# A change to a kernel

A Trainium2 kernel in Tile for eight cores. Each change is traced through the code before it is run; then its result is given, and at the end why.

## The inputs

From the reference program:

~~~python
kernel_name = 'mk_adj_preln_d1_adj_r2_415518'
_drawn_inputs = setup_float32
def setup_float32(seed: int=0):
    np.random.seed(seed)
    _w = jnp.asarray
    def _rec_inputs():
        import jax
        import jax.numpy as jnp
        _gk = jax.random.key(0)
        x = -0.0005207 + 1.001 * jax.random.normal(jax.random.fold_in(_gk, 1), (8192, 256), jnp.float32)
        _a = jax.random.bernoulli(jax.random.fold_in(_gk, 2), 0.000976562, (8192, 8192))
        _a = jnp.logical_or(_a, jnp.eye(8192, dtype=bool))
        _af = _a.astype(jnp.float32)
        _af = _af * jax.random.uniform(jax.random.fold_in(_gk, 3), (8192, 8192), jnp.float32, 0.05, 1)
        adj = _af
        return (x, adj)
    x, adj = _rec_inputs()
    def _L0_gnn_setup():
        import jax, jax.numpy as jnp
        import numpy as np
        N = 2048
        IN_F = 256
        OUT_F = 256
        key = jax.random.key(0)
        k1, k2, k3, k4 = jax.random.split(key, 4)
        x = jax.random.normal(k1, (N, IN_F), dtype=jnp.float32)
        adj = jax.random.uniform(k2, (N, N), dtype=jnp.float32)
        bound = 1.0 / np.sqrt(IN_F)
        W = jax.random.uniform(k3, (OUT_F, IN_F), minval=-bound, maxval=bound, dtype=jnp.float32)
        b = jax.random.uniform(k4, (OUT_F,), minval=-bound, maxval=bound, dtype=jnp.float32)
        return {'x': x, 'adj': adj, 'W': W, 'b': b}
    _L0_gnn_all = _L0_gnn_setup()
    _L0_gnn_in = {k: v for k, v in _L0_gnn_all.items() if k in ('W', 'b')}
    del _L0_gnn_all
    return {'x': x, 'adj': adj, 'L0_gnn_W': _L0_gnn_in['W'], 'L0_gnn_b': _L0_gnn_in['b']}
def setup_float32(seed=0):
    import zlib
    import numpy as np
    out = dict(_drawn_inputs(seed))
    spreads = {}
    factors = {}
    for name, (base, spread) in spreads.items():
        noise = np.random.default_rng([zlib.crc32(name.encode()), seed]).standard_normal(out[name].shape)
        drawn = base * np.exp(spread * noise) if base else spread * noise
        out[name] = jnp.asarray(drawn.astype(out[name].dtype))
    for name, factor in factors.items():
        out[name] = (out[name] * factor).astype(out[name].dtype)
    return out
def setup_inputs():
    return {k: jnp.asarray(v).astype(jnp.bfloat16) for k, v in setup_float32(0).items()}
~~~

## The kernel

This version passes the check below.

~~~python
import concourse.tile as tile
from concourse import mybir
from concourse.libnrt import (
    CoreAddress,
    get_dma_mask_from_physical,
    logical_to_physical_core_id,
)
from concourse.masks import make_identity
BF = mybir.dt.bfloat16
F32 = mybir.dt.float32
U32 = mybir.dt.uint32
ACT = mybir.ActivationFunctionType
ALU = mybir.AluOpType
ENG = mybir.EngineType
GROUP = [list(range(8))]
EPS = 1e-5
STEPS = 8
BUDGET = [0, 16, 32, 48, 56, 56, 56, 36]
def input_shard_spec():
    eight = ("core_a", "core_b", "hbm")
    return {"x": (eight, None), "adj": (eight, None)}
def route_to_rank0(arm):
    logical = arm.logical - arm.logical % 8
    phys = logical_to_physical_core_id(logical, arm.node_id_4)
    to = CoreAddress.from_physical(phys)
    return to.pnc, to.rid, get_dma_mask_from_physical(arm.pa.phys, phys)
def kernel(tc, ins, outs):
    nc = tc.nc
    x, adj, W, b = ins["x"], ins["adj"], ins["L0_gnn_W"], ins["L0_gnn_b"]
    out = outs[0]
    adj_v = adj.rearrange("(m bb x e) (c a w) -> bb e a x m c w", m=4, bb=4, x=32, e=2, c=8, a=4)
    x_v = x.rearrange("(m bb x e) f -> m x bb (e f)", m=4, bb=4, x=32, e=2)
    out_v = out.rearrange("(c m bb x e) f -> bb e m x c f", c=8, m=4, bb=4, x=32, e=2)
    with (
        tc.sbuf_pool(name="const", bufs=1) as cp,
        tc.sbuf_pool(name="work", bufs=2) as wp,
        tc.sbuf_pool(name="stage", bufs=2) as sp,
        tc.sbuf_pool(name="tpool", bufs=20) as tp,
        tc.psum_pool(name="acc", bufs=1) as pacc,
        tc.psum_pool(name="pmisc", bufs=1) as pm,
    ):
        ident = cp.tile([128, 128], BF, name="ident")
        identf = cp.tile([128, 128], F32, name="identf")
        ind = cp.tile([128, 4, 32], F32, name="ind")
        qmask = cp.tile([128, 4], F32, name="qmask")
        wsb = cp.tile([128, 2, 256], BF, name="wsb")
        wT = cp.tile([128, 2, 256], BF, name="wT")
        bsb = cp.tile([128, 256], BF, name="bsb")
        xt = cp.tile([128, STEPS, 256], BF, name="xt")
        xb = cp.tile([128, STEPS, 256], F32, name="xb")
        dcol = cp.tile([128, STEPS], F32, name="dcol")
        st = cp.tile([128, STEPS, 6], F32, name="st")
        mv = cp.tile([128, STEPS, 2], F32, name="mv")
        rstd = cp.tile([128, STEPS], F32, name="rstd")
        nmr = cp.tile([128, STEPS], F32, name="nmr")
        mhalf = cp.tile([128, STEPS], F32, name="mhalf")
        G = [cp.tile([128, 8, 256], BF, name=f"G{k}") for k in range(STEPS)]
        R = [cp.tile([128, 8, 256], BF, name=f"R{k}") for k in range(STEPS)]
        po = [pacc.tile([128, 2, 256], F32, name=f"po{i}") for i in range(4)]
        stage, T, todo, started = {}, {}, [], set()
        left = {i: 64 for i in range(STEPS)}
        hT, hw = {}, {}
        def load(k, ms=range(4)):
            if k not in stage:
                stage[k] = sp.tile([128, 4, 8, 256], BF, name="A")
            src = adj_v[k // 2, k % 2]
            for m in ms:
                for a in range(4):
                    nc.sync.dma_start(out=stage[k][32 * a : 32 * a + 32, m], in_=src[a][:, m])
        def norm_a(k):
            h = wp.tile([128, 256], BF, name="h")
            nc.scalar.activation(
                h[:], xt[:, k, :], ACT.Relu, bias=nmr[:, k : k + 1], scale=rstd[:, k : k + 1]
            )
            ph = pm.tile([128, 2, 128], BF, name="pt", bufs=2)
            for fh in range(2):
                nc.tensor.transpose(ph[:, fh, :], h[:, 128 * fh : 128 * fh + 128], ident[:])
            hT[k] = wp.tile([128, 2, 128], BF, name="hT")
            nc.vector.tensor_copy(hT[k][:], ph[:])
        def norm_b(k):
            hw[k] = pm.tile([128, 256], F32, name="pw")
            for fh in range(2):
                nc.tensor.matmul(
                    hw[k][:], lhsT=hT[k][:, fh, :], rhs=wT[:, fh, :], start=(fh == 0), stop=(fh == 1)
                )
        def pe_block(i, s, c):
            bb, e = s // 2, s % 2
            bank, half = i // 2, i % 2
            left[i] -= 1
            lhsT = T[i, bb][:].bitcast(BF).rearrange("p c m (x e) -> p c e (m x)", e=2)
            nc.tensor.matmul(
                po[bank][:, half, :],
                lhsT=lhsT[:, c, e, :],
                rhs=G[s][:, c, :],
                start=bank not in started,
                stop=left[i] == 0,
                skip_group_check=True,
            )
            started.add(bank)
        def run(n):
            for _ in range(min(n, len(todo))):
                pe_block(*todo.pop(0))
        order = tc.manual_schedule(engines={ENG.PE, ENG.SP, ENG.DVE, ENG.Activation})
        with (
            tc.collective(
                replica_groups=GROUP, shared_outs=[t[:] for t in G + R], sems=2 * STEPS
            ) as cc,
            order,
        ):
            load(0, [0])
            for m in range(4):
                nc.sync.dma_start(
                    out=xt[32 * m : 32 * m + 32].rearrange("p (bb e) f -> p bb (e f)", e=2), in_=x_v[m]
                )
            nc.sync.dma_start(out=wsb[:], in_=W.rearrange("(h p) f -> p h f", p=128))
            load(0, [1, 2, 3])
            nc.sync.dma_start(out=bsb[:], in_=b[:].partition_broadcast(128))
            nc.gpsimd.memset(mhalf[:], -0.5)
            make_identity(nc, ident[:])
            make_identity(nc, identf[:])
            nc.vector.reduce_sum(
                ind[:, 0, :], identf[:].rearrange("p (a y) -> p y a", a=4), axis=mybir.AxisListType.X
            )
            for a in range(1, 4):
                nc.vector.tensor_copy(ind[:, a, :], ind[:, 0, :])
            nc.vector.reduce_sum(
                qmask[:], identf[:].rearrange("p (a y) -> p a y", a=4), axis=mybir.AxisListType.X
            )
            for k in range(STEPS):
                nc.vector.bn_stats(st[:, k, :], xt[:, k, :])
                nc.vector.bn_aggr(mv[:, k, :], st[:, k, :])
                if k in (0, STEPS - 1):
                    s = slice(0, 1) if k == 0 else slice(1, STEPS)
                    n = s.stop - s.start
                    nc.vector.tensor_scalar(rstd[:, s], mv[:, s, 1], EPS, None, op0=ALU.add)
                    nc.gpsimd.tensor_tensor(
                        out=rstd[:, s], in0=rstd[:, s], in1=mhalf[:, :n], op=ALU.pow
                    )
            for s in (slice(0, 1), slice(1, STEPS)):
                nc.vector.scalar_tensor_tensor(
                    out=nmr[:, s], in0=mv[:, s, 0], scalar=-1.0, in1=rstd[:, s],
                    op0=ALU.mult, op1=ALU.mult,
                )
            for fh in range(2):
                pw = pm.tile([128, 2, 128], BF, name="pt", bufs=2)
                for oh in range(2):
                    nc.tensor.transpose(pw[:, oh, :], wsb[:, oh, 128 * fh : 128 * fh + 128], ident[:])
                nc.scalar.copy(wT[:, fh, :], pw[:].rearrange("p a c -> p (a c)"))
            for k in range(STEPS):
                A = stage.pop(k)
                flat = A[:].rearrange("p m c w -> p m (c w)")
                if k + 1 < STEPS:
                    load(k + 1)
                rs = wp.tile([128, 4], F32, name="rs")
                if k == 0:
                    nc.scalar.activation(
                        flat[:, 0], flat[:, 0], ACT.Copy, accum_out=rs[:, 0:1]
                    )
                norm_a(k)
                for m in range(1 if k == 0 else 0, 3):
                    nc.scalar.activation(
                        flat[:, m], flat[:, m], ACT.Copy, accum_out=rs[:, m : m + 1]
                    )
                norm_b(k)
                nc.gpsimd.tensor_tensor(out=xb[:, k, :], in0=xt[:, k, :], in1=bsb[:], op=ALU.add)
                nc.vector.tensor_scalar(
                    flat[:, 3], flat[:, 3], 1.0, 0.0, op0=ALU.mult, op1=ALU.add,
                    accum_out=rs[:, 3:4],
                )
                pd = pm.tile([128, 4], F32, name="pd")
                nc.tensor.matmul(
                    pd[:], lhsT=ind[:].rearrange("p a y -> p (a y)"), rhs=rs[:], start=True, stop=True
                )
                Au = A[:].rearrange("p m c w -> p (m c w)").bitcast(U32).rearrange(
                    "p (m c bb x) -> p m c bb x", m=4, c=8, bb=4
                )
                def flip(bb):
                    t = tp.tile([128, 8, 4, 32], U32, name="T")
                    T[k, bb] = t
                    nc.vector.transpose(
                        out=t[:].rearrange("p c m x -> p m c x"), in_=Au[:, :, :, bb, :]
                    )
                flip(0)
                deg = wp.tile([128, 1], F32, name="deg")
                dj = wp.tile([128, 4], F32, name="dj")
                nc.vector.scalar_tensor_tensor(
                    out=dj[:], in0=pd[:], scalar=1.0, in1=qmask[:], op0=ALU.add, op1=ALU.mult,
                    accum_out=deg[:],
                )
                d = dcol[:, k : k + 1]
                nc.gpsimd.tensor_tensor(out=d, in0=deg[:], in1=mhalf[:, 0:1], op=ALU.pow)
                flip(1)
                g = wp.tile([128, 256], BF, name="g", bufs=3)
                nc.vector.tensor_scalar(g[:], hw[k][:], d, None, op0=ALU.mult)
                cc.remote_dma_broadcast_einops(
                    G[k][:], g[:], remote_sem=cc.sems[k], repeat="R p f -> S p R f"
                )
                cc.wait_inc(cc.sems[k], 16, acquire=[G[k][:]])
                flip(2)
                flip(3)
                nc.vector.scalar_tensor_tensor(
                    out=xb[:, k, :], in0=g[:], scalar=d, in1=xb[:, k, :], op0=ALU.mult, op1=ALU.add
                )
                if k > 0:
                    todo += [(i, k - 1, c) for i in range(k) for c in range(8)]
                    todo += [(k, s, c) for s in range(k) for c in range(8)]
                    todo.sort()
                run(BUDGET[k])
            todo += [(i, STEPS - 1, c) for i in range(STEPS) for c in range(8)]
            todo.sort()
            for i in range(STEPS):
                while todo and todo[0][0] == i:
                    pe_block(*todo.pop(0))
                nc.vector.scalar_tensor_tensor(
                    out=R[i][:, 0, :], in0=po[i // 2][:, i % 2, :], scalar=dcol[:, i : i + 1],
                    in1=xb[:, i, :], op0=ALU.mult, op1=ALU.add,
                )
            for arm in tc.SwitchCoreId([ENG.Pool, ENG.SP]):
                rank = arm.logical % 8
                pid, rid, mask = route_to_rank0(arm)
                for i in range(STEPS):
                    sem = cc.sems[STEPS + i]
                    if rank:
                        cc.remote_dma(
                            R[i][:, rank, :], R[i][:, 0, :], remote_sem=sem,
                            pid=pid, routing_id=rid, dma_engine_mask=mask,
                        )
                        continue
                    cc.wait_inc(sem, 3 * 16 + 4 * 8, acquire=[R[i][:, 1:, :]])
                    for m in range(4):
                        nc.sync.dma_start(
                            out=out_v[i // 2, i % 2, m], in_=R[i][32 * m : 32 * m + 32]
                        )
~~~

## The check

Each version is built for the chip and then run in the instruction-level simulator with its race detector on. The run must end, and the outputs must be finite and agree with the reference within bounds. A version can fail by a data race, a semaphore race, a deadlock, NaN or inf, wrong values, a read of memory that it has not written, or a refusal by the build. The simulator fills memory that was never written with NaN and refuses most reads of bytes that still belong to an earlier tile. Tile gives a tile its slot at its first write; tiles of one tag take their slots in the order in which the code first writes them, while other ready work may be reordered; a deadlock over slots is found when the kernel is built.

## Change 1, to the kernel above

~~~diff
--- before.py
+++ after.py
@@ -15,7 +15,7 @@
 GROUP = [list(range(8))]
 EPS = 1e-5
 STEPS = 8
-BUDGET = [0, 16, 32, 48, 56, 56, 56, 36]
+BUDGET = [0, 8, 24, 40, 44, 52, 52, 52, 32]
 def input_shard_spec():
     eight = ("core_a", "core_b", "hbm")
     return {"x": (eight, None), "adj": (eight, None)}
@@ -34,15 +34,15 @@
     with (
         tc.sbuf_pool(name="const", bufs=1) as cp,
         tc.sbuf_pool(name="work", bufs=2) as wp,
-        tc.sbuf_pool(name="stage", bufs=2) as sp,
+        tc.sbuf_pool(name="stage", bufs=5) as sp,
         tc.sbuf_pool(name="tpool", bufs=20) as tp,
         tc.psum_pool(name="acc", bufs=1) as pacc,
         tc.psum_pool(name="pmisc", bufs=1) as pm,
     ):
         ident = cp.tile([128, 128], BF, name="ident")
         identf = cp.tile([128, 128], F32, name="identf")
-        ind = cp.tile([128, 4, 32], F32, name="ind")
-        qmask = cp.tile([128, 4], F32, name="qmask")
+        ind = cp.tile([128, 32], F32, name="ind")
+        ones = cp.tile([1, 128], F32, name="ones")
         wsb = cp.tile([128, 2, 256], BF, name="wsb")
         wT = cp.tile([128, 2, 256], BF, name="wT")
         bsb = cp.tile([128, 256], BF, name="bsb")
@@ -57,28 +57,43 @@
         G = [cp.tile([128, 8, 256], BF, name=f"G{k}") for k in range(STEPS)]
         R = [cp.tile([128, 8, 256], BF, name=f"R{k}") for k in range(STEPS)]
         po = [pacc.tile([128, 2, 256], F32, name=f"po{i}") for i in range(4)]
+        junk = R[STEPS - 1][:].rearrange("p r f -> p (r f)")
         stage, T, todo, started = {}, {}, [], set()
         left = {i: 64 for i in range(STEPS)}
-        hT, hw = {}, {}
-        def load(k, ms=range(4)):
-            if k not in stage:
-                stage[k] = sp.tile([128, 4, 8, 256], BF, name="A")
+        h, hT, hw, rs, g = {}, {}, {}, {}, {}
+        def load(k, halves=(0, 1)):
             src = adj_v[k // 2, k % 2]
-            for m in ms:
-                for a in range(4):
-                    nc.sync.dma_start(out=stage[k][32 * a : 32 * a + 32, m], in_=src[a][:, m])
-        def norm_a(k):
-            h = wp.tile([128, 256], BF, name="h")
+            for mh in halves:
+                stage[k, mh] = sp.tile([128, 2, 8, 256], BF, name="A")
+                for m in range(2):
+                    for a in range(4):
+                        nc.sync.dma_start(
+                            out=stage[k, mh][32 * a : 32 * a + 32, m], in_=src[a][:, 2 * mh + m]
+                        )
+        def stats(k):
+            nc.vector.bn_stats(st[:, k, :], xt[:, k, :])
+            nc.vector.bn_aggr(mv[:, k, :], st[:, k, :])
+        def inv_std(lo, hi):
+            s = slice(lo, hi)
+            nc.vector.tensor_scalar(rstd[:, s], mv[:, s, 1], EPS, None, op0=ALU.add)
+            nc.gpsimd.tensor_tensor(out=rstd[:, s], in0=rstd[:, s], in1=mhalf[:, s], op=ALU.pow)
+            nc.vector.scalar_tensor_tensor(
+                out=nmr[:, s], in0=mv[:, s, 0], scalar=-1.0, in1=rstd[:, s],
+                op0=ALU.mult, op1=ALU.mult,
+            )
+        def norm_h(k):
+            h[k] = wp.tile([128, 256], BF, name="h")
             nc.scalar.activation(
-                h[:], xt[:, k, :], ACT.Relu, bias=nmr[:, k : k + 1], scale=rstd[:, k : k + 1]
-            )
-            ph = pm.tile([128, 2, 128], BF, name="pt", bufs=2)
+                h[k][:], xt[:, k, :], ACT.Relu, bias=nmr[:, k : k + 1], scale=rstd[:, k : k + 1]
+            )
+        def norm_t(k):
+            ph = pm.tile([128, 2, 128], BF, name="pt")
             for fh in range(2):
-                nc.tensor.transpose(ph[:, fh, :], h[:, 128 * fh : 128 * fh + 128], ident[:])
+                nc.tensor.transpose(ph[:, fh, :], h[k][:, 128 * fh : 128 * fh + 128], ident[:])
             hT[k] = wp.tile([128, 2, 128], BF, name="hT")
             nc.vector.tensor_copy(hT[k][:], ph[:])
-        def norm_b(k):
-            hw[k] = pm.tile([128, 256], F32, name="pw")
+        def norm_w(k):
+            hw[k] = pm.tile([128, 256], F32, name="pw", bufs=2)
             for fh in range(2):
                 nc.tensor.matmul(
                     hw[k][:], lhsT=hT[k][:, fh, :], rhs=wT[:, fh, :], start=(fh == 0), stop=(fh == 1)
@@ -100,112 +115,121 @@
         def run(n):
             for _ in range(min(n, len(todo))):
                 pe_block(*todo.pop(0))
-        order = tc.manual_schedule(engines={ENG.PE, ENG.SP, ENG.DVE, ENG.Activation})
+        def act_sum(k, m):
+            src = stage[k, m // 2][:, m % 2].rearrange("p c w -> p (c w)")
+            nc.scalar.activation(junk, src, ACT.Copy, accum_out=rs[k][:, m : m + 1])
+        def dve_sum(k, m):
+            src = stage[k, m // 2][:, m % 2].rearrange("p c w -> p (c w)")
+            nc.vector.tensor_scalar(
+                src, src, 1.0, 0.0, op0=ALU.mult, op1=ALU.add, accum_out=rs[k][:, m : m + 1]
+            )
+        def flip(k, mh, bb):
+            if mh == 0:
+                T[k, bb] = tp.tile([128, 8, 4, 32], U32, name="T")
+            src = stage[k, mh][:].rearrange("p m c w -> p (m c w)").bitcast(U32).rearrange(
+                "p (m c bb x) -> p m c bb x", m=2, c=8, bb=4
+            )
+            nc.vector.transpose(
+                out=T[k, bb][:].rearrange("p c m x -> p m c x")[:, 2 * mh : 2 * mh + 2],
+                in_=src[:, :, :, bb, :],
+            )
+        order = tc.manual_schedule(
+            engines={ENG.PE, ENG.SP, ENG.DVE, ENG.Activation, ENG.Pool}
+        )
         with (
             tc.collective(
                 replica_groups=GROUP, shared_outs=[t[:] for t in G + R], sems=2 * STEPS
             ) as cc,
             order,
         ):
-            load(0, [0])
             for m in range(4):
                 nc.sync.dma_start(
                     out=xt[32 * m : 32 * m + 32].rearrange("p (bb e) f -> p bb (e f)", e=2), in_=x_v[m]
                 )
             nc.sync.dma_start(out=wsb[:], in_=W.rearrange("(h p) f -> p h f", p=128))
-            load(0, [1, 2, 3])
+            load(0)
             nc.sync.dma_start(out=bsb[:], in_=b[:].partition_broadcast(128))
             nc.gpsimd.memset(mhalf[:], -0.5)
+            nc.gpsimd.memset(ones[:], 1.0)
+            warm = wp.tile([128, 1], F32, name="warm", bufs=1)
+            nc.scalar.activation(warm[:], mhalf[:, 0:1], ACT.Relu)
             make_identity(nc, ident[:])
-            make_identity(nc, identf[:])
+            nc.vector.tensor_copy(identf[:], ident[:])
             nc.vector.reduce_sum(
-                ind[:, 0, :], identf[:].rearrange("p (a y) -> p y a", a=4), axis=mybir.AxisListType.X
-            )
-            for a in range(1, 4):
-                nc.vector.tensor_copy(ind[:, a, :], ind[:, 0, :])
-            nc.vector.reduce_sum(
-                qmask[:], identf[:].rearrange("p (a y) -> p a y", a=4), axis=mybir.AxisListType.X
-            )
-            for k in range(STEPS):
-                nc.vector.bn_stats(st[:, k, :], xt[:, k, :])
-                nc.vector.bn_aggr(mv[:, k, :], st[:, k, :])
-                if k in (0, STEPS - 1):
-                    s = slice(0, 1) if k == 0 else slice(1, STEPS)
-                    n = s.stop - s.start
-                    nc.vector.tensor_scalar(rstd[:, s], mv[:, s, 1], EPS, None, op0=ALU.add)
-                    nc.gpsimd.tensor_tensor(
-                        out=rstd[:, s], in0=rstd[:, s], in1=mhalf[:, :n], op=ALU.pow
-                    )
-            for s in (slice(0, 1), slice(1, STEPS)):
-                nc.vector.scalar_tensor_tensor(
-                    out=nmr[:, s], in0=mv[:, s, 0], scalar=-1.0, in1=rstd[:, s],
-                    op0=ALU.mult, op1=ALU.mult,
-                )
+                ind[:], identf[:].rearrange("p (a y) -> p y a", a=4), axis=mybir.AxisListType.X
+            )
+            stats(0)
+            inv_std(0, 1)
+            for k in range(1, STEPS):
+                stats(k)
+            inv_std(1, STEPS)
+            norm_h(0)
             for fh in range(2):
-                pw = pm.tile([128, 2, 128], BF, name="pt", bufs=2)
+                pw = pm.tile([128, 2, 128], BF, name="pt")
                 for oh in range(2):
                     nc.tensor.transpose(pw[:, oh, :], wsb[:, oh, 128 * fh : 128 * fh + 128], ident[:])
                 nc.scalar.copy(wT[:, fh, :], pw[:].rearrange("p a c -> p (a c)"))
+            norm_t(0)
+            norm_w(0)
             for k in range(STEPS):
-                A = stage.pop(k)
-                flat = A[:].rearrange("p m c w -> p m (c w)")
                 if k + 1 < STEPS:
                     load(k + 1)
-                rs = wp.tile([128, 4], F32, name="rs")
+                rs[k] = wp.tile([128, 4], F32, name="rs")
+                act_sum(k, 0)
+                for bb in range(4):
+                    flip(k, 0, bb)
+                act_sum(k, 1)
+                act_sum(k, 2)
+                if k > 0:
+                    nc.vector.scalar_tensor_tensor(
+                        out=xb[:, k - 1, :], in0=g[k - 1][:], scalar=dcol[:, k - 1 : k],
+                        in1=xb[:, k - 1, :], op0=ALU.mult, op1=ALU.add,
+                    )
+                n = BUDGET[k]
                 if k == 0:
-                    nc.scalar.activation(
-                        flat[:, 0], flat[:, 0], ACT.Copy, accum_out=rs[:, 0:1]
+                    norm_h(1)
+                run(n // 2)
+                if k + 1 < STEPS:
+                    norm_t(k + 1)
+                dve_sum(k, 3)
+                run(n - n // 2)
+                pd = pm.tile([128, 1], F32, name="pd")
+                nc.tensor.matmul(
+                    pd[:], lhsT=ones[:], rhs=ones[:, 0:1], start=True, stop=False, skip_group_check=True
+                )
+                for m in range(4):
+                    nc.tensor.matmul(
+                        pd[32 * m : 32 * m + 32], lhsT=ind[:], rhs=rs[k][:, m : m + 1],
+                        start=False, stop=True, skip_group_check=True, tile_position=(0, 32 * m),
                     )
-                norm_a(k)
-                for m in range(1 if k == 0 else 0, 3):
-                    nc.scalar.activation(
-                        flat[:, m], flat[:, m], ACT.Copy, accum_out=rs[:, m : m + 1]
-                    )
-                norm_b(k)
+                for bb in range(4):
+                    flip(k, 1, bb)
+                d = dcol[:, k : k + 1]
+                if k + 1 < STEPS:
+                    norm_w(k + 1)
+                deg = wp.tile([128, 1], F32, name="deg")
+                nc.scalar.copy(deg[:], pd[:])
+                nc.gpsimd.tensor_tensor(out=d, in0=deg[:], in1=mhalf[:, 0:1], op=ALU.pow)
+                g[k] = wp.tile([128, 256], BF, name="g", bufs=3)
+                nc.scalar.activation(g[k][:], hw[k][:], ACT.Copy, scale=d)
+                cc.remote_dma_broadcast_einops(
+                    G[k][:], g[k][:], remote_sem=cc.sems[k], repeat="R p f -> S p R f"
+                )
+                cc.wait_inc(cc.sems[k], 16, acquire=[G[k][:]])
                 nc.gpsimd.tensor_tensor(out=xb[:, k, :], in0=xt[:, k, :], in1=bsb[:], op=ALU.add)
-                nc.vector.tensor_scalar(
-                    flat[:, 3], flat[:, 3], 1.0, 0.0, op0=ALU.mult, op1=ALU.add,
-                    accum_out=rs[:, 3:4],
-                )
-                pd = pm.tile([128, 4], F32, name="pd")
-                nc.tensor.matmul(
-                    pd[:], lhsT=ind[:].rearrange("p a y -> p (a y)"), rhs=rs[:], start=True, stop=True
-                )
-                Au = A[:].rearrange("p m c w -> p (m c w)").bitcast(U32).rearrange(
-                    "p (m c bb x) -> p m c bb x", m=4, c=8, bb=4
-                )
-                def flip(bb):
-                    t = tp.tile([128, 8, 4, 32], U32, name="T")
-                    T[k, bb] = t
-                    nc.vector.transpose(
-                        out=t[:].rearrange("p c m x -> p m c x"), in_=Au[:, :, :, bb, :]
-                    )
-                flip(0)
-                deg = wp.tile([128, 1], F32, name="deg")
-                dj = wp.tile([128, 4], F32, name="dj")
-                nc.vector.scalar_tensor_tensor(
-                    out=dj[:], in0=pd[:], scalar=1.0, in1=qmask[:], op0=ALU.add, op1=ALU.mult,
-                    accum_out=deg[:],
-                )
-                d = dcol[:, k : k + 1]
-                nc.gpsimd.tensor_tensor(out=d, in0=deg[:], in1=mhalf[:, 0:1], op=ALU.pow)
-                flip(1)
-                g = wp.tile([128, 256], BF, name="g", bufs=3)
-                nc.vector.tensor_scalar(g[:], hw[k][:], d, None, op0=ALU.mult)
-                cc.remote_dma_broadcast_einops(
-                    G[k][:], g[:], remote_sem=cc.sems[k], repeat="R p f -> S p R f"
-                )
-                cc.wait_inc(cc.sems[k], 16, acquire=[G[k][:]])
-                flip(2)
-                flip(3)
-                nc.vector.scalar_tensor_tensor(
-                    out=xb[:, k, :], in0=g[:], scalar=d, in1=xb[:, k, :], op0=ALU.mult, op1=ALU.add
-                )
-                if k > 0:
-                    todo += [(i, k - 1, c) for i in range(k) for c in range(8)]
+                if k + 2 < STEPS:
+                    norm_h(k + 2)
+                if k + 1 < STEPS:
+                    todo += [(i, k, c) for i in range(k + 1) for c in range(8)]
                     todo += [(k, s, c) for s in range(k) for c in range(8)]
                     todo.sort()
-                run(BUDGET[k])
+            nc.vector.scalar_tensor_tensor(
+                out=xb[:, STEPS - 1, :], in0=g[STEPS - 1][:], scalar=dcol[:, STEPS - 1 : STEPS],
+                in1=xb[:, STEPS - 1, :], op0=ALU.mult, op1=ALU.add,
+            )
+            todo += [(STEPS - 1, s, c) for s in range(STEPS - 1) for c in range(8)]
+            todo.sort()
+            run(BUDGET[STEPS])
             todo += [(i, STEPS - 1, c) for i in range(STEPS) for c in range(8)]
             todo.sort()
             for i in range(STEPS):
~~~

### Trace

1. Hunks in diff order.
- `BUDGET` has nine entries and runs before the append.
- `stage` goes to 5 slots of half tiles `[128, 2, 8, 256]`.
- `ind` shrinks to `[128, 32]`, `qmask` goes, and `ones [1, 128]` comes.
- `junk` is a view of all of `R[7]`.
- `load`, `stats`, `inv_std`, `norm_h`/`norm_t`/`norm_w`, `act_sum`, `dve_sum` and `flip` are split out. `pt` drops to one buffer and `pw` rises to two.
- Pool joins the manual order.
- In the main loop, `pd` is `[128, 1]` from five matmuls, ACT copies `deg` and makes `g`, the `xb` add follows the wait, and the `xb` update moves one trip later.

2. SBUF bytes per partition.
- const: ident 256, identf 512, ind 128, ones 512, wsb 1024, wT 1024, bsb 512, xt 4096, xb 8192, dcol 32, st 192, mv 64, rstd/nmr/mhalf 96, G and R 65536. Sum 82176.
- work: h 1024, hT 1024, rs 64 and deg 64 (padded to 32), g 1536, warm 32. Sum 3744.
- stage 5 × 8192 = 40960; tpool 20 × 4096 = 81920.
- Total 208800. The Trainium skill's SBUF page gives about 208 KiB usable, leaving about 4,000 bytes. It fits; any hidden reservation of the collective is not printed.

3. PSUM banks: `po` 4, `pt` 1, `pw` 2, `pd` 1. That is exactly eight.

4. Stage slots. Half j = 2k + mh reuses the slot of half j−5. Trip k loads halves 2k+2 and 2k+3, which need 2k−3 and 2k−2, both consumed by trip k−1. At k=1, half 4 takes the fifth slot and half 5 waits for half 0, read by `act_sum(0, 0)`, `act_sum(0, 1)` and the first four flips. At k=6, halves 14 and 15 need 9 and 10, from trips 4 and 5. No SP wait points forward.

5. Do 20 T slots suffice when `T[0, 3]` lives until G[7]? `todo` by trip:
- k=1 runs 8, k=2 runs 24, k=3 runs 40: each empties the list.
- k=4 holds 56 and runs 44, ending inside (3,2); 12 remain.
- k=5 holds 84 and runs 52: (0..2,4), the rest of (3,2), (3,3), (3,4), (4,0); 32 remain.
- k=6 holds 120 and runs 52: (0..3,5), (4,1), (4,2), half of (4,3); 68 remain.
- k=7 holds 172 and runs 52; 120 remain.

Tiles 20–23 at k=5 need four free slots. After k=4, the bb=0 and bb=1 tiles of i=0,1,2 and `T[3, 0]` are done: seven. k=6 needs eight cumulatively; trip 5 finishes `T[3, 1]`, giving eight. k=7 needs twelve; trip 6 finishes `T[0..3, 2]` and `T[4, 0]`, giving thirteen. Each trip's requirement is met by PE work of earlier trips, so no flip waits on PE work behind it.

6. Are all products present once? After trip 7 there remain (4,6), (5,0..6), (6,0..6); adding (7,0..6) makes 176. `run(32)` takes (4,6) and (5,0..2), then (i,7) is added for all i. Every i reaches 64, matching `left`. `started` still sets start once per bank, so the second half overwrites cleared bits as before.

7. Engine orders, checked for cycles.
- ACT at trip k does three sums, `deg`, `g`, `norm_h(k + 2)`. `h[1]` is made at k=0 before `norm_t(1)`; `h[k+1]` otherwise at trip k−1.
- PE does blocks, `norm_t(k + 1)`, blocks, `pd`, `norm_w(k + 1)`. `pd` needs `rs[k]` from ACT and DVE, neither of which needs `norm_w`.
- The single `pt` slot frees with `scalar.copy` to wT or with the hT copy. Between the two `pw` tiles, PE waits on ACT, whose queue holds only `norm_h(0)` in front.
- `hw[k+1]` takes the slot of `hw[k-1]`, freed by `g[k-1]`.

8. Could Pool in manual order stop the group? Pool does the pow, the broadcast of `g[k]`, `wait_inc(cc.sems[k], 16)`, then the `xb` add. Each core sends k before it waits for k. DVE at trip k+1 waits for that `xb` add before its hT copy and `dve_sum`, so cores move in step, but no core needs a peer's k+1 to send k+1. By induction from k=0 it advances.

9. `pd` arithmetic. The first matmul has K=1, M=128, N=1 and writes 1.0 on all partitions with start. Then `pd[32m:32m+32]` adds the sum over p of `ind[p, y] * rs[p, m]`, with `ind` nonzero where p % 32 = y. That equals the old masked column plus 1. The PSUM page says start clears the bank on the quadrants written and a write sets bits per quadrant and column, so all four later writes accumulate.

Legality: output start 32m agrees with `tile_position=(0, 32 * m)`. Could K=1 and K=128 be clashing row tiles? Both use row group 0, so they are not disjoint row tiles; the TensorE page also has matmuls starting and finishing in program order. The skill does not show the builder's own check on this pairing. `ones` is fully set by `memset(ones[:], 1.0)`.

10. Operand legality elsewhere. `inv_std` uses `mhalf[:, s]`, all of which is set. `g` is an ACT Copy from PSUM with a `[128, 1]` scale into bf16 SBUF; the ScalarE page allows pointer scales. `deg` moves to SBUF before Pool reads it, so Pool never touches PSUM. `flip` has 2048 words as 2×8×4×32 on both sides; mh=0 and mh=1 fill m 0–1 and 2–3, so T is whole before `pe_block` reads it.

11. Does `dve_sum` race with ACT? It rewrites m=3, while `act_sum` reads m=0,1,2. `flip(k, 1, bb)` follows it in tracked order, and values are unchanged by ×1.

12. Is `junk` safe on rank 0, where peers write `R[7][:, rank, :]`? A peer sends `R[7]` after `pe_block(7, 7, c)`, which reads G[7] after `wait_inc(cc.sems[7], 16)`. Rank 0's share of G[7] comes from `g[7]`, from d, from `pd`, whose matmuls read the `rs[7]` that `act_sum(7, 2)` writes along with the last junk. So every junk write on rank 0 precedes the peer's send across cores. Locally, the final `R[7][:, 0, :]` write on DVE and the acquire of `R[i][:, 1:, :]` come later on tracked bytes. `R[0..6]` are untouched by junk.

13. `xb` lifetime: Pool writes `xb[:, k]` at trip k; DVE updates it at k+1 with `g[k]` (three buffers) and `dcol`; slot 7 is updated after the loop, before the R step. All are written before they are read.

14. Weighing. No certain fault was met. The riskiest new access is scratch in the shared `R[7]`, closed by `rhs=rs[k][:, m : m + 1]` feeding the broadcast that peers must wait for. Remaining doubt lies in the builder's view of the mixed tile shapes in `pd` and in the margin of about 4,000 bytes. The forecast is a pass.

Verdict before the run: it passes the check (chance of passing: 77 in 100).

### Result

The version passed the check.

## Why change 1 passed

A near version was refused by the build:

~~~text
ValueError: I-222 (InstTensorCopy): ins[0], tensor 'pt_218', is in PSUM, which the Pool engine (nc.gpsimd) cannot read or write, and the compiler refuses it. Issue this instruction on nc.vector or nc.scalar, or give it a tensor in SBUF
~~~

From that version to this one:

~~~diff
--- before.py
+++ after.py
@@ -87,10 +87,10 @@
                 h[k][:], xt[:, k, :], ACT.Relu, bias=nmr[:, k : k + 1], scale=rstd[:, k : k + 1]
             )
-        def norm_t(k, eng):
+        def norm_t(k):
             ph = pm.tile([128, 2, 128], BF, name="pt")
             for fh in range(2):
                 nc.tensor.transpose(ph[:, fh, :], h[k][:, 128 * fh : 128 * fh + 128], ident[:])
             hT[k] = wp.tile([128, 2, 128], BF, name="hT")
-            eng.tensor_copy(hT[k][:], ph[:])
+            nc.vector.tensor_copy(hT[k][:], ph[:])
         def norm_w(k):
             hw[k] = pm.tile([128, 256], F32, name="pw", bufs=2)
@@ -170,5 +170,5 @@
                     nc.tensor.transpose(pw[:, oh, :], wsb[:, oh, 128 * fh : 128 * fh + 128], ident[:])
                 nc.scalar.copy(wT[:, fh, :], pw[:].rearrange("p a c -> p (a c)"))
-            norm_t(0, nc.gpsimd)
+            norm_t(0)
             norm_w(0)
             for k in range(STEPS):
@@ -186,5 +186,4 @@
                         in1=xb[:, k - 1, :], op0=ALU.mult, op1=ALU.add,
                     )
-                dve_sum(k, 3)
                 n = BUDGET[k]
                 if k == 0:
@@ -192,9 +191,7 @@
                 run(n // 2)
                 if k + 1 < STEPS:
-                    norm_t(k + 1, nc.gpsimd)
-                run(n // 4)
-                if k + 1 < STEPS:
-                    norm_w(k + 1)
-                run(n - n // 2 - n // 4)
+                    norm_t(k + 1)
+                dve_sum(k, 3)
+                run(n - n // 2)
                 pd = pm.tile([128, 1], F32, name="pd")
                 nc.tensor.matmul(
@@ -209,5 +206,9 @@
                     flip(k, 1, bb)
                 d = dcol[:, k : k + 1]
-                nc.gpsimd.tensor_tensor(out=d, in0=pd[:], in1=mhalf[:, 0:1], op=ALU.pow)
+                if k + 1 < STEPS:
+                    norm_w(k + 1)
+                deg = wp.tile([128, 1], F32, name="deg")
+                nc.scalar.copy(deg[:], pd[:])
+                nc.gpsimd.tensor_tensor(out=d, in0=deg[:], in1=mhalf[:, 0:1], op=ALU.pow)
                 g[k] = wp.tile([128, 256], BF, name="g", bufs=3)
                 nc.scalar.activation(g[k][:], hw[k][:], ACT.Copy, scale=d)
~~~

The near version gave Pool work whose operands lie in PSUM; change 1 as printed gives Pool none. Pool computes `d` by `pow`, and `pd` lies in PSUM; `norm_t` evacuates `ph`, tag `pt`, also in PSUM. The rule comes from the message and agrees with the Trainium skill's PSUM page: GpSimd cannot touch PSUM, and the build refuses it.

The near version broke it at `eng.tensor_copy(hT[k][:], ph[:])`, called with `nc.gpsimd`. The message names `InstTensorCopy` and `pt_218`, which fits that line. Here `nc.vector.tensor_copy(hT[k][:], ph[:])` keeps it legal.

The near version also had `in0=pd[:]` on `nc.gpsimd`. The message does not name it; it would likely have been refused next (not run). Here `nc.scalar.copy(deg[:], pd[:])` puts the value in SBUF first. The kernel before the change read `pd` on VectorE, through `dj`.

The other risky access, scratch in `R[7]`, is ordered by code: the last `act_sum` writes a column of `rs[7]`, which feeds `pd`, `g[7]` and the broadcast. Each peer's `pe_block` on `G[7]` awaits that broadcast before it sends `R[7]`.

On a chip. No chip run of this version is shown, and a pass in the simulator leaves that open.

The trace in hindsight. The forecast was right. Step 10 decided it ("Pool never touches PSUM") and step 12 closed the scratch in `R[7]`.

Step 7 is false in "holds only norm_h(0) in front": the `warm` activation stands there too.

Step 8 is false in listing `wait_inc` among what Pool does and in resting "so cores move in step" on Pool's `xb` add: the call only declares a count and holds no engine, so Pool's `xb` add need not wait. Later accesses to `G[k]` wait. The cores do keep step, but through PE: its blocks on `G[k]` in trip k+1 come before the `pd` matmuls that lead to `g[k + 1]`.

Step 10 is false in "flip has 2048 words as 2×8×4×32 on both sides": one flip moves 2×8×32 = 512 words; 2048 is the whole half stage.

The result settles that the builder accepts the 1-row and 128-row matmuls into `pd`, and the margin of about 4,000 bytes.

To carry over. When a change moves an evacuation or a small scalar computation onto Pool, check for each operand whether its tile comes from a PSUM pool, and look for a VectorE or ScalarE copy to SBUF before Pool's first read.
